# A change to a kernel

A Trainium2 kernel in raw Bass. Each change is traced through the code before it is run; then its result is given, and at the end why.

## The inputs

From the reference program:

~~~python
kernel_name = 'mk_xattn_ffn_d1_seqx_r8_2d0b1d'
~~~

The reference program's inputs, by name, type and shape:

~~~text
x: float32 [64, 64, 256]
ctx_2048: float32 [64, 64, 256]
_lenS2: int32 [64]
L0_xattn_w_q: float32 [256, 256]
L0_xattn_b_q: float32 [256]
L0_xattn_w_k: float32 [256, 256]
L0_xattn_b_k: float32 [256]
L0_xattn_w_v: float32 [256, 256]
L0_xattn_b_v: float32 [256]
L0_xattn_w_k_img: float32 [256, 256]
L0_xattn_b_k_img: float32 [256]
L0_xattn_w_v_img: float32 [256, 256]
L0_xattn_b_v_img: float32 [256]
L0_xattn_w_o: float32 [256, 256]
L0_xattn_b_o: float32 [256]
L0_xattn_g_q: float32 [256]
L0_xattn_g_k: float32 [256]
L0_xattn_g_k_img: float32 [256]
L0_ffn_gate_w: float32 [32, 256]
L0_ffn_Rg: float32 [128, 256]
L0_ffn_Ru: float32 [128, 256]
L0_ffn_Rd: float32 [128, 176]
L0_ffn_Ug: float32 [32, 128, 128]
L0_ffn_Cg: float32 [32, 176, 128]
L0_ffn_Uu: float32 [32, 128, 128]
L0_ffn_Cu: float32 [32, 176, 128]
L0_ffn_Ud: float32 [32, 128, 128]
L0_ffn_Cd: float32 [32, 256, 128]
L0_ffn_s_Rg: float32 [128, 256]
L0_ffn_s_Ug: float32 [128, 128]
L0_ffn_s_Cg: float32 [352, 128]
L0_ffn_s_Ru: float32 [128, 256]
L0_ffn_s_Uu: float32 [128, 128]
L0_ffn_s_Cu: float32 [352, 128]
L0_ffn_s_Rd: float32 [128, 352]
L0_ffn_s_Ud: float32 [128, 128]
L0_ffn_s_Cd: float32 [256, 128]
~~~

## The kernel

This version passes the check below. Parts that the changes do not touch are left out, as marked.

~~~python
from contextlib import ExitStack
import numpy as np
import concourse.bass as bass
from concourse import mybir
F32 = mybir.dt.float32
BF16 = mybir.dt.bfloat16
I32 = mybir.dt.int32
U32 = mybir.dt.uint32
ALU = mybir.AluOpType
ACT = mybir.ActivationFunctionType
AX = mybir.AxisListType
P = 128
BATCH, SEQ, DIM = 64, 64, 256
TOKENS = BATCH * SEQ
TILES = TOKENS // P
CH = DIM // P
HEADS, HD = 16, 16
PAIRS = HEADS // 2
GROUPS, GH = 2, 4
EXPERTS, TOPK = 32, 4
# ... lines 21 to 26 stand in the diff
SPAD = SCH * P
CAP = TOKENS + P
ETILES = (TOKENS * TOPK + EXPERTS * (P - 1)) // P + 1
DUMP = EXPERTS * CAP
FULL = TOKENS * TOPK // P
SPARE = ETILES - FULL
LN_EPS, RMS_EPS = 1e-5, 1e-6
ROW = DIM + 1
RAW = 2 * (RANK + INNER) + RANK + DIM
def live(i, n):
    return not isinstance(i, int) or 0 <= i < n
def past(i, k):
    return not isinstance(i, int) or i >= k
# ... lines 40 to 53 left out
def build(nc, a):
    ctx = ExitStack()
    with ctx:
        def sb(name, shape, dt=F32):
            return ctx.enter_context(nc.sbuf_tensor(name, shape, dt))
        def ps(name, shape):
            return ctx.enter_context(nc.psum_tensor(name, shape, F32))
# ... lines 61 to 68 left out
        ident = sb("ident", [P, P])
        tri = sb("tri", [P, P])
        ones = sb("ones", [P, P])
        tri_h = sb("tri_h", [P, P], BF16)
        ones_h = sb("ones_h", [P, P], BF16)
        headmask = sb("headmask", [P, GH])
        eiota = sb("eiota", [P, EXPERTS])
        ebase = sb("ebase", [P, EXPERTS])
        mhalf = sb("mhalf", [P, 2])
        wq = sb("wq", [P, CH, DIM])
        wkv = sb("wkv", [P, CH, 2 * DIM])
        wo = sb("wo", [P, CH, DIM])
        bq = sb("bq", [P, DIM])
        bk = sb("bk", [P, DIM])
        bo = sb("bo", [P, DIM])
        bv = sb("bv", [P, CH])
        gq = sb("gq", [P, CH])
# ... lines 86 to 92 stand in the diff
        down_w = sb("down_w", [P, EXPERTS, DIM])
        sup_w = sb("sup_w", [P, 2, SPAD])
        sdown_w = sb("sdown_w", [P, DIM])
# ... lines 96 to 108 stand in the diff
        def entries(engine, part, first, count, top, why):
            src = part[0:1, first:first + count] if isinstance(first, int) else part[0:1, bass.ds(first, count)]
            return nc.values_load_multi_w_load_instructions(
                src, engines=[engine], min_val=0, max_val=top, skip_runtime_bounds_check_because=why)[1]
        with ExitStack() as cx:
            def asb(name, shape, dt=F32):
                return cx.enter_context(nc.sbuf_tensor(name, shape, dt))
            def asem(name):
                return cx.enter_context(nc.semaphore(name))
            assert EXPERTS == TILES
            raw = asb("raw", [P, 2, RAW])
            o_ug, o_cg, o_uu, o_cu = 0, RANK, RANK + INNER, 2 * RANK + INNER
            o_ud, o_cd = 2 * (RANK + INNER), 2 * (RANK + INNER) + RANK
            sraw = asb("sraw", [P, 3 * RANK + 2 * SHARED + DIM])
            s_ug, s_cg, s_uu, s_cu = 0, RANK, RANK + SHARED, 2 * RANK + SHARED
            s_ud, s_cd = 2 * (RANK + SHARED), 2 * (RANK + SHARED) + RANK
# ... lines 125 to 172 left out
            s_ps = bank03[:, 0:GROUPS, :]
            kv_ps = bank03[:, 2, :]
            qkt_ps = bank03[:, 3, :].rearrange("p (c t) -> p c t", c=2 * CH)
            y_ps = bank4[:, DIM:2 * DIM]
            pt_ps = bank4[:, :].rearrange("p (c t) -> p c t", c=4)
            r_ps = bank5[:, 480:480 + EXPERTS]
            c_ps = bank5[:, 448:448 + EXPERTS]
            o_ps = bank5[:, 0:PAIRS * 2 * (HD + 1)].rearrange("p (g r d) -> p g r d", g=PAIRS, r=2)
            x2t_ps = bank6[:, 0:DIM]
            rgl_ps = bank6[:, 0:DIM + EXPERTS]
            xnt_ps = bank7[:, 0:DIM].rearrange("p (c t) -> p c t", c=CH)
            q_ps = bank7[:, 0:DIM]
            up_ps = bank7[:, 0:2 * INNER]
            down_ps = bank6[:, 0:DIM]
            ld_x, ld_ctx, ld_xres, v2_in, st_x1, st_x2t, sc_out = (
                [asem(f"{n}{k}") for k in range(2)]
                for n in ("ld_x", "ld_ctx", "ld_xres", "v2_in", "st_x1", "st_x2t", "sc_out"))
            ld_raw = [asem(f"ld_raw{k}") for k in range(2)]
            down_psum, down_kept, up_psum, up_kept = (asem(n) for n in ("down_psum", "down_kept", "up_psum", "up_kept"))
            st_fill = asem("st_fill")
            rows_done = asem("rows_done")
            ld_first, ld_next, ld_then, ld_shared = (
                asem(n) for n in ("ld_first", "ld_next", "ld_then", "ld_shared"))
# ... lines 196 to 201 stand in the diff
            xnt_psum, xnt_done, q_psum, kv_psum = (asem(n) for n in ("xnt_psum", "xnt_done", "q_psum", "kv_psum"))
            qb_done, kb_done, v_done, ssq_done, msq_done, rqk_done, kn_done = (
                asem(n) for n in ("qb_done", "kb_done", "v_done", "ssq_done", "msq_done", "rqk_done", "kn_done"))
            qkt_psum, ktm_done, s_psum, smax_done, ssub_done, prob_done = (
                asem(n) for n in ("qkt_psum", "ktm_done", "s_psum", "smax_done", "ssub_done", "prob_done"))
            pt_psum, pt0_done, pt1_done, o_psum, rsum_done, on_done, ot_psum, ot_done, y_psum, xrb_done, x1_done = (
                asem(n) for n in ("pt_psum", "pt0_done", "pt1_done", "o_psum", "rsum_done", "on_done", "ot_psum", "ot_done",
                                  "y_psum", "xrb_done", "x1_done"))
            ln2_st, ln2_mv, ln2_ve, ln2_rstd, xn2_done, x2t_psum, x2t_done = (
                asem(n) for n in ("ln2_st", "ln2_mv", "ln2_ve", "ln2_rstd", "xn2_done", "x2t_psum", "x2t_done"))
            rgu_psum, rgu_done, top_done, ntop_done, topi_done, topif_done, gexp_done, wden_done = (
                asem(n) for n in ("rgu_psum", "rgu_done", "top_done", "ntop_done", "topi_done",
                                  "topif_done", "gexp_done", "wden_done"))
            chosen_done, member_done, r_psum, rowof_done, picked_done, slotf_done, sloti_done, free_done = (
                asem(n) for n in ("chosen_done", "member_done", "r_psum", "rowof_done", "picked_done",
# ... lines 217 to 237 left out
            ld_no, found_done, found_psum = (asem(n) for n in ("ld_no", "found_done", "found_psum"))
            chain = asem("chain")
            def at_step(s, n):
                return isinstance(s, int) and s == n
            with nc.Block() as block:
                @block.sync
                def _(sp):
                    def constants(loads, done):
                        for tile, name in loads:
                            src = a[name].broadcast_to([P, DIM]) if name in ("bq", "bk", "bo") else a[name]
                            sp.dma_start(tile[:], src).then_inc(done, 16)
                    def body(s, ph):
                        i, b = s, ph % 2
                        if live(i, TILES):
                            if past(i, 2):
# ... lines 253 to 256 left out
                        if live(i, TILES):
                            if past(i, 2):
                                sp.wait_ge(kv_psum, i - 1)
                            src = ctx_t[i] if isinstance(i, int) else \
                                ctx_t[bass.ds(i, 1), :, :, :].rearrange("t p c k -> (t p) c k")
                            sp.dma_start(ctxt[:, b, :, :], src).then_inc(ld_ctx[b], 16)
# ... lines 263 to 265 left out
                        if live(i, TILES):
                            if past(i, 2):
# ... lines 268 to 274 left out
                        if live(i, TILES):
                            sp.wait_ge(v_done, i + 1)
                            if past(i, 2):
                                sp.wait_ge(o_psum, i - 1)
                            for n in range(2):
                                for r in range(2):
                                    sp.dma_start(v2[SEQ * r:SEQ * (r + 1), b, n, r, :, :],
                                                 v17[SEQ * n:SEQ * (n + 1), b, r, :, :]).then_inc(v2_in[b], 16)
                        i, b = s - 4, ph % 2
                        if live(i, TILES):
                            sp.wait_ge(x2t_done, i + 1)
                            sp.dma_start(at(xn2t_d, i), xn2t[:, b, :, :].rearrange("p c t -> p (c t)"))\
                                .then_inc(st_x2t[b], 16)
                        e, b = s, ph % 2
                        if live(e, EXPERTS):
                            if past(e, 2):
                                sp.wait_ge(up_psum, e - 1)
# ... lines 292 to 297 stand in the diff
                            sp.dma_start(srd_w[:, 0:2, :], a["srd"][0:2 * P].rearrange("(c p) r -> p c r", p=P))\
                                .then_inc(ld_shared, 16)
                            sp.dma_start(srd_w[0:SLAST, 2, :], a["srd"][2 * P:SHARED]).then_inc(ld_shared, 16)
                        if isinstance(s, int) and TILES <= s < TILES + 4:
                            n = SPARE * P // 4
                            k = s - TILES
                            sp.dma_start(xs_d[DUMP + k * n:DUMP + (k + 1) * n, :], a["spare"][k * n:(k + 1) * n])\
                                .then_inc(st_fill, 16)
# ... lines 306 to 311 stand in the diff
                        sp.wait_ge(st_x2t[k], 16 * TILES // 2)
                @block.tensor
                def _(pe):
                    def rank(s, ph):
                        i, b = s - 5, (ph - 5) % 2
                        if not live(i, TILES):
                            return
                        if live(s - 3, TILES):
                            pe.wait_ge(on_done, s - 2)
                        pe.wait_ge(member_done, i + 1)
                        nc.tensor.matmul(r_ps, tri_h[:, :], member[:, b, :], start=True, stop=True)
                        nc.tensor.matmul(c_ps, ones_h[:, :], member[:, b, :], start=True, stop=True).then_inc(r_psum, 1)
                    def p_turn(s, ph, r):
# ... lines 325 to 327 left out
                        if r == 0:
                            pe.wait_ge(prob_done, i + 1)
                            if past(i, 1):
# ... lines 331 to 333 left out
                        for k in range(4):
                            blk = 4 * r + k
                            m = nc.tensor.transpose(pt_ps[:, k, :], prob[:, b, blk, :], ident[:, :])
# ... lines 337 to 353 left out
                    def x_turn(s, ph):
# ... lines 355 to 360 left out
                        for c in range(CH):
                            m = nc.tensor.transpose(xnt_ps[:, c, :], xn1[:, b, c * P:(c + 1) * P], ident[:, :])
# ... lines 363 to 371 left out
                    def kv_in(s, ph):
# ... lines 373 to 377 left out
                        if past(i, 1):
# ... lines 379 to 384 left out
                    def qk_turn(s, ph):
# ... lines 386 to 390 left out
                        for c in range(CH):
                            nc.tensor.transpose(qkt_ps[:, c, :], qb[:, b, c * P:(c + 1) * P], ident[:, :])
                        for c in range(CH):
                            m = nc.tensor.transpose(qkt_ps[:, CH + c, :], kb[:, b, c * P:(c + 1) * P], ident[:, :])
                        m.then_inc(qkt_psum, 1)
                    def scores_ready(s, ph):
# ... lines 397 to 400 left out
                        if past(i, 1):
                            pe.wait_ge(ssub_done, i)
                    def scores(s, ph):
# ... lines 404 to 406 left out
                        for c in range(CH):
                            for n in range(2):
                                for g in range(GROUPS):
                                    feats = slice(64 * g, 64 * (g + 1))
# ... lines 411 to 414 left out
                    def x2_turn(s, ph):
# ... lines 416 to 419 left out
                        if past(i, 1):
# ... lines 421 to 423 left out
                        for c in range(CH):
                            m = nc.tensor.transpose(x2t_ps[:, c * P:(c + 1) * P], xn2[:, b, c * P:(c + 1) * P], ident[:, :])
# ... lines 426 to 434 left out
                    def o_turn(s, ph):
# ... lines 436 to 439 left out
                        for c in range(CH):
                            m = nc.tensor.transpose(pt_ps[:, c, :], on[:, b, c * P:(c + 1) * P], ident[:, :])
                        m.then_inc(ot_psum, 1)
                    def project(s, ph):
# ... lines 444 to 447 left out
                        for c in range(CH):
                            m = nc.tensor.matmul(y_ps, ot[:, b, c, :], wo[:, c, :], start=(c == 0), stop=(c == CH - 1))
                        m.then_inc(y_psum, 1)
                    def down_product(s, ph):
# ... lines 452 to 457 left out
                        nc.tensor.matmul(down_ps, raw[:, b, o_ud:o_ud + RANK], raw[:, b, o_cd:o_cd + DIM],
                                         start=True, stop=True).then_inc(down_psum, 1)
                    def up_products(s, ph):
# ... lines 461 to 465 left out
                        nc.tensor.matmul(up_ps[:, 0:INNER], raw[:, b, o_ug:o_ug + RANK],
                                         raw[:, b, o_cg:o_cg + INNER], start=True, stop=True)
                        nc.tensor.matmul(up_ps[:, INNER:2 * INNER], raw[:, b, o_uu:o_uu + RANK],
                                         raw[:, b, o_cu:o_cu + INNER], start=True, stop=True).then_inc(up_psum, 1)
                    def bias_product():
                        pe.wait_ge(set_up, 2 + CH)
                        pe.wait_ge(ld_then, 16 * len(loads_then))
                        for c in range(CH):
                            m = nc.tensor.matmul(bank4[:, 0:DIM], bv_cols[:, c, :], wo[:, c, :],
# ... lines 475 to 503 left out
                    for k in range(2):
                        m = nc.tensor.matmul(bank6[0:1, k * P:(k + 1) * P], found[:, k:k + 1],
                                             ident[:, :], start=True, stop=True)
                    m.then_inc(found_psum, 1)
                    pe.wait_ge(ld_shared, 4 * 16)
                    nc.tensor.matmul(bank03[:, 0, 0:SHARED], sraw[:, s_ug:s_ug + RANK], sraw[:, s_cg:s_cg + SHARED],
                                     start=True, stop=True)
                    nc.tensor.matmul(bank03[:, 1, 0:SHARED], sraw[:, s_uu:s_uu + RANK], sraw[:, s_cu:s_cu + SHARED],
                                     start=True, stop=True)
                    nc.tensor.matmul(bank03[:, 2, 0:DIM], sraw[:, s_ud:s_ud + RANK], sraw[:, s_cd:s_cd + DIM],
                                     start=True, stop=True).then_inc(sh_psum, 1)
                @block.scalar
                def _(act):
                    act.wait_ge(preset, 3)
                    def p_keep(s, ph, r, done):
# ... lines 519 to 522 left out
                        nc.scalar.activation(probt[:, b, 4 * r:4 * r + 4, :], pt_ps, ACT.Copy).then_inc(done, 1)
                    def body(s, ph):
# ... lines 525 to 527 left out
                        if live(i, TILES):
                            act.wait_ge(xnt_psum, i + 1)
                            nc.scalar.activation(xn1t[:, b, :, :], xnt_ps, ACT.Copy).then_inc(xnt_done, 1)
# ... lines 531 to 534 left out
                        if live(i, TILES):
                            act.wait_ge(qkt_psum, i + 1)
                            for c in range(CH):
                                nc.scalar.activation(qt[:, b, c, :], qkt_ps[:, c, :], ACT.Copy,
# ... lines 539 to 541 left out
                        if live(i, TILES):
                            kt = qkt_ps[:, CH:2 * CH, :].rearrange("p c (n k) -> p (c n) k", n=2)
                            for g in range(GH):
                                m = nc.scalar.activation(ktm[:, b, :, g, :], kt, ACT.Copy, scale=headmask[:, g:g + 1])
                            m.then_inc(ktm_done, 1)
                        p_keep(s, ph, 1, pt1_done)
                        if live(e, EXPERTS):
                            nc.scalar.activation(col(down_w, e), down_ps, ACT.Copy).then_inc(down_kept, 1)
                        i, b = s - 4, ph % 2
                        if live(i, TILES):
                            act.wait_ge(x2t_psum, i + 1)
                            if past(i, 2):
                                act.wait_ge(st_x2t[b], landed(i, 2, b) - 16)
                            nc.scalar.activation(xn2t[:, b, :, :].rearrange("p c t -> p (c t)"), x2t_ps,
                                                 ACT.Copy).then_inc(x2t_done, 1)
                        i, b = s - 1, (ph - 1) % 2
                        if live(i, TILES):
                            act.wait_ge(qb_done, i + 1)
                            if past(i, 1):
# ... lines 561 to 567 left out
                            if past(i, 2):
                                act.wait_ge(v2_in[b], landed(i, 2, b, 64) - 64)
                            nc.scalar.activation(
                                v17[:, b, :, :, 0:HD],
                                kv_ps[:, DIM:2 * DIM].rearrange("p (r g d) -> p r g d", r=2, g=PAIRS),
                                ACT.Copy).then_inc(v_done, 1)
                        i, b = s - 5, (ph - 5) % 2
                        if live(i, TILES):
# ... lines 576 to 581 left out
                            if past(i, 2):
                                act.wait_ge(sc_out[b], landed(i, 2, b, 64) - 64)
                            nc.scalar.activation(rgu[:, b, :, 0:DIM],
                                                 rgl[:, b, 0:DIM].unsqueeze(1).broadcast_to([P, TOPK, DIM]), ACT.Copy)
                            nc.scalar.activation(rgu[:, b, :, DIM:ROW].rearrange("p k o -> p (k o)"), col(names, i),
                                                 ACT.Copy).then_inc(rows_done, 1)
                        i, b = s - 3, (ph - 3) % 2
                        if live(i, TILES):
                            act.wait_ge(ot_psum, i + 1)
                            nc.scalar.activation(ot[:, b, :, :], pt_ps[:, 0:CH, :], ACT.Copy).then_inc(ot_done, 1)
# ... lines 592 to 595 left out
                        if live(i, TILES):
                            act.wait_ge(rgu_psum, i + 1)
                            if past(i, 2):
                                act.wait_ge(topi_done, i - 1)
                            nc.scalar.activation(rgl[:, b, :], rgl_ps, ACT.Copy).then_inc(rgu_done, 1)
                        if live(e, EXPERTS):
                            nc.scalar.activation(col(up_w, e), up_ps, ACT.Copy).then_inc(up_kept, 1)
# ... lines 603 to 609 left out
                def _(pool):
                    def scatter(s, ph, first, last):
# ... lines 612 to 614 left out
                        for k in range(first, last):
# ... lines 616 to 618 left out
                    def body(s, ph):
# ... lines 620 to 635 left out
                        if live(i, TILES):
                            if past(i, 2):
# ... lines 638 to 652 left out
                def _(dve):
# ... lines 654 to 664 left out
                    def slot_rows(s, ph):
# ... lines 666 to 669 left out
                        nc.vector.tensor_tensor(picked[:, b, :, :], chosen[:, b, :, :],
                                                rowof[:, b, :].unsqueeze(1).broadcast_to([P, TOPK, EXPERTS]),
                                                ALU.mult).then_inc(picked_done, 1)
# ... lines 673 to 675 left out
                        if past(i, 2):
# ... lines 677 to 695 left out
                    def norm1(s, ph):
                        i, b = s, ph % 2
                        if not live(i, TILES):
                            return
                        dve.wait_ge(ln1_rstd, i + 1)
                        nc.vector.tensor_scalar(xn1[:, b, :], xin[:, b, :], mean1[:, b, 0:1], rstd1[:, b, :],
                                                ALU.subtract, ALU.mult).then_inc(xn1_done, 1)
# ... lines 703 to 734 left out
                    def o_norm(s, ph):
# ... lines 736 to 742 left out
                        nc.vector.tensor_tensor(
                            ov, o_ps[:, :, :, 0:HD].rearrange("p g r d -> p (g r) d"),
                            rsum[:, b, :, :].rearrange("p g r -> p (g r)").unsqueeze(2).broadcast_to([P, HEADS, HD]),
                            ALU.mult).then_inc(on_done, 1)
                    def mean_square(s, ph):
# ... lines 748 to 751 left out
                        nc.vector.tensor_scalar(ssq[:, b, :], ssq[:, b, :], 1.0 / DIM, RMS_EPS, ALU.mult, ALU.add)\
                            .then_inc(msq_done, 1)
                    def k_norm(s, ph):
# ... lines 755 to 758 left out
                        nc.vector.tensor_scalar(kb[:, b, :], kb[:, b, :], rqk[:, b, 1:2], None, ALU.mult)\
                            .then_inc(kn_done, 1)
                    def gate_top(s, ph):
# ... lines 762 to 769 left out
                        nc.vector.tensor_scalar(ntop[:, b, :], top8[:, b, 0:1], -1.0, None, ALU.mult).then_inc(ntop_done, 1)
# ... lines 771 to 795 left out
                    def gate_weights(s, ph):
# ... lines 797 to 800 left out
                        nc.vector.scalar_tensor_tensor(out=wden[:, b, 0:1], in0=zsum[:, b, 0:1], scalar=1e-20,
                                                       in1=zsum[:, b, 1:2], op0=ALU.mult, op1=ALU.add)\
# ... lines 803 to 806 left out
                        nc.vector.tensor_scalar(col(weights, i), etop[:, b, :], wden[:, b, 1:2], None, ALU.mult)
                    def residual(s, ph):
# ... lines 809 to 813 left out
                        if past(i, 2):
                            dve.wait_ge(st_x1[b], landed(i, 2, b) - 16)
                        nc.vector.tensor_tensor(x1[:, b, :], y_ps, xrb[:, b, :], ALU.add).then_inc(x1_done, 1)
                        dve.wait_ge(x1_done, i + 1)
                        nc.vector.bn_stats(stats2[:, b, :], x1[:, b, :]).then_inc(ln2_st, 1)
                    def norm2(s, ph):
# ... lines 820 to 823 left out
                        nc.vector.tensor_scalar(xn2[:, b, :], x1[:, b, :], mean2[:, b, 0:1], rstd2[:, b, :],
                                                ALU.subtract, ALU.mult).then_inc(xn2_done, 1)
                    def set_up_biases():
                        dve.wait_ge(ld_next, 16 * len(loads_next))
                        nc.vector.tensor_tensor(gqk[:, :], gq[:, :], gk[:, :], ALU.mult).then_inc(set_up, 1)
                        dve.wait_ge(set_up, 1)
                        nc.vector.tensor_scalar(gqk[:, :], gqk[:, :], float(HD) ** -0.5, None, ALU.mult)\
                            .then_inc(set_up, 1)
                        for c in range(CH):
                            nc.vector.tensor_scalar(bv_cols[:, c, :], ones[:, :], bv[:, c:c + 1], None, ALU.mult)\
                                .then_inc(set_up, 1)
                    def body(s, ph):
                        if at_step(s, 1):
                            dve.wait_ge(ld_first, 16 * len(loads_first))
                        if at_step(s, 2):
                            set_up_biases()
                        if at_step(s, 3):
                            dve.wait_ge(ld_then, 16 * len(loads_then))
                            nc.vector.tensor_copy(tri_h[:, :], tri[:, :]).then_inc(halves_done, 1)
                            nc.vector.tensor_copy(ones_h[:, :], ones[:, :]).then_inc(halves_done, 1)
                            nc.vector.tensor_copy(free[:, :], ebase[:, :]).then_inc(free_done, 1)
                            dve.wait_ge(bias_psum, 1)
                            nc.vector.tensor_tensor(bo[:, :], bank4[:, 0:DIM], bo[:, :], ALU.add).then_inc(bo_done, 1)
# ... lines 847 to 857 stand in the diff
                            rank_keep(s, ph)
                        residual(s, ph)
                        choose(s, ph)
                        gate_weights(s, ph)
                        norm2(s, ph)
                        slot_rows(s, ph)
                    run(dve, body)
                    done = [0]
                    def step(ins):
                        ins.then_inc(chain, 1)
                        done[0] += 1
                        dve.wait_ge(chain, done[0])
# ... lines 870 to 872 left out
                    step(nc.vector.tensor_tensor(total_f[:, :], free[:, :], ebase[:, :], ALU.subtract))
# ... lines 874 to 876 left out
                    step(nc.vector.tensor_tensor_scan(ends[:, :], ones[:, 0:EXPERTS], tiles_f[:, :], 0.0,
                                                      ALU.mult, ALU.add))
                    step(nc.vector.tensor_tensor(over[:, :], ends[:, :], tile_no[:, 0:1].broadcast_to([P, EXPERTS]),
                                                 ALU.is_le))
                    step(nc.vector.tensor_tensor(skipped[:, :], over[:, :], tiles_f[:, :], ALU.mult))
# ... lines 882 to 884 left out
                    step(nc.vector.tensor_scalar(start[:, :], start[:, :], float(P), None, ALU.mult))
                    nc.vector.tensor_scalar(found[:, 0:1], owner[:, :], float(EXPERTS - 1), None, ALU.min)
                    step(nc.vector.scalar_tensor_tensor(out=row[:, :], in0=owner[:, :], scalar=float(CAP),
                                                        in1=start[:, :], op0=ALU.mult, op1=ALU.add))
# ... lines 889 to 891 left out
                    nc.vector.tensor_copy(table[:, 0, LOOK + FULL:LOOK + ETILES], eiota[0:1, :])
                    nc.vector.scalar_tensor_tensor(out=table[:, 1, LOOK + FULL:LOOK + ETILES], in0=tiles_f[0:1, :],
                                                   scalar=float(P), in1=ebase[0:1, :], op0=ALU.mult, op1=ALU.add)
                    dve.wait_ge(found_psum, 1)
                    step(nc.vector.tensor_copy(
                        table[:, :, LOOK:LOOK + FULL],
                        bank6[0:1, 0:2 * P].rearrange("p (c t) -> p c t", c=2)))
                    nc.vector.memset(sup_w[:, :, SHARED:SPAD], 0.0)
                    dve.wait_ge(sh_psum, 1)
                    nc.vector.tensor_copy(sup_w[:, 0, 0:SHARED], bank03[:, 0, 0:SHARED])
                    nc.vector.tensor_copy(sup_w[:, 1, 0:SHARED], bank03[:, 1, 0:SHARED])
                    step(nc.vector.tensor_copy(sdown_w[:, :], bank03[:, 2, 0:DIM]))
        with ExitStack() as cx:
            def esb(name, shape, dt=F32):
                return cx.enter_context(nc.sbuf_tensor(name, shape, dt))
            def esem(name):
                return cx.enter_context(nc.semaphore(name))
            RING, AHEAD = 4, 8
# ... lines 910 to 927 stand in the diff
             yo_done, name_done, fenced) = (esem(n) for n in (
# ... lines 929 to 935 stand in the diff
                if not isinstance(s, int) or s >= EXPERTS // 2:
                    return
                if s % GROUP == 0:
                    free_row[engine] = entries(engine, counts, first + s, GROUP, DUMP - P,
                                               "a region's base and at most TOKENS tokens")
                dst = xs_d[bass.ds(free_row[engine][s % GROUP], P), :].rearrange("(a b) d -> a (b d)", a=16)
                eng.dma_start(dst, a["tails"][first + s]).then_inc(tail_out[engine], 16)
            def run_experts(eng, body):
                pipeline(eng, 2 * AHEAD, N, N + LAG, AHEAD, body)
            DEPTH = 4
            x2t = esb("x2t", [P, DEPTH, CH, P])
            xr1 = esb("xr1", [P, DEPTH, DIM])
            rt = esb("rt", [P, 2, 2, P])
            sg = esb("sg", [P, 2, SCH, P])
            sh = esb("sh", [P, 2, SCH, P])
            srt = esb("srt", [P, 2, P])
            wts = esb("wts", [P, DEPTH, TOPK])
            got = esb("got", [P, DEPTH, TOPK, DIM])
            scaled = esb("scaled", [P, 2, 2, DIM])
            part = esb("part", [P, 2, 2, DIM])
            acc = esb("acc", [P, 2, 3, DIM])
            rt_ps = bank03[:, 0, 0:2 * P]
            g_ps = bank03[:, 1, 0:SPAD]
            u_ps = bank03[:, 2, 0:SPAD]
            srt_ps = bank03[:, 3, 0:P]
            sy_ps = [bank7[:, 0:DIM], bank6[:, 0:DIM]]
# ... lines 962 to 971 left out
            with nc.Block() as block:
                @block.sync
                def _(sp):
                    first = [None]
                    def expert(s, ph):
                        fill_tail(sp, mybir.EngineType.SP, s, 0)
                        i, b = s, ph % AHEAD
                        if live(i, N):
                            if b % RING == 0:
                                first[0] = entries(mybir.EngineType.SP, table[:, 1, :], i + LOOK, RING,
                                                   DUMP + (SPARE - 1) * P,
                                                   "clamped when the table was made")
                            if past(i, AHEAD):
                                sp.wait_ge(name_done, i - AHEAD + 1)
                            sp.dma_start(xg[:, b, :], xs_d[bass.ds(first[0][b % RING], P), :]).then_inc(ld_xg[b], 16)
# ... lines 987 to 989 left out
                    with sp.Fori(0, (N - FULL) // AHEAD) as g:
                        for u in range(AHEAD):
                            expert(g * AHEAD + (FULL + u), u)
                    def combine(s, ph):
                        i, b = s, ph % DEPTH
                        if live(i, TILES):
                            if past(i, DEPTH):
# ... lines 997 to 1000 left out
                        if live(i, TILES):
                            if past(i, DEPTH):
                                sp.wait_ge(sum_done, 3 * (i - DEPTH + 1))
                            sp.dma_start(xr1[:, b, :], at(x1_d, i)).then_inc(ld_x1[b], 16)
                            if isinstance(i, int) and i == 0:
                                for k in range(RING):
                                    sp.wait_ge(st_y[k], 16 * N // RING)
# ... lines 1008 to 1016 left out
                @block.tensor
                def _(pe):
                    owners = [None]
                    def expert(s, ph):
                        if ph % AHEAD == 0:
                            owners[0] = entries(mybir.EngineType.PE, table[:, 0, :], s - DOWN + LOOK,
                                                DOWN - UP + AHEAD, EXPERTS - 1,
                                                "clamped to the last expert when the table was made")
                        def weight(w, lag):
                            e = owners[0][DOWN - lag + ph % AHEAD]
                            return w[:, bass.ds(e, 1), :].rearrange("p e n -> p (e n)")
                        i, b = s - DOWN, (ph - DOWN) % 2
                        if live(i, N):
# ... lines 1030 to 1057 stand in the diff
                                             start=True, stop=True).then_inc(gu_psum, 1)
                        i = s - TURN
                        if live(i, N):
                            b = (ph - TURN) % AHEAD
                            pe.wait_ge(ld_xg[b], landed(i, AHEAD, b))
                            if past(i, 1):
                                pe.wait_ge(xgt_done, i)
                            for c in range(2):
                                m = nc.tensor.transpose(xgt_ps[:, c * P:(c + 1) * P],
                                                        xg[:, b, c * P:(c + 1) * P], ident[:, :])
                            m.then_inc(xgt_psum, 1)
                    run_experts(pe, expert)
                    def combine(s, ph):
                        i, b = s - 4, ph % 2
                        if live(i, TILES):
                            if past(i, 2):
# ... lines 1074 to 1093 left out
                                m = nc.tensor.matmul(u_ps[:, c * P:(c + 1) * P], sup_w[:, 1, c * P:(c + 1) * P],
                                                     rt[:, b, 1, :], start=True, stop=True)
                            m.then_inc(u_psum, 1)
                        i, b = s - 1, (ph - 1) % 2
                        if live(i, TILES):
                            d = (ph - 1) % DEPTH
                            pe.wait_ge(ld_x2t[d], landed(i, DEPTH, d))
                            for r in range(2):
                                for c in range(CH):
                                    m = nc.tensor.matmul(rt_ps[:, r * P:(r + 1) * P], srgu_w[:, c, r, :],
                                                         x2t[:, d, c, :], start=(c == 0), stop=(c == CH - 1))
                            m.then_inc(rt_psum, 1)
                    run_combine(pe, combine)
# ... lines 1107 to 1116 stand in the diff
                            nc.scalar.activation(gated[:, b, :], gu_ps[b][:, 0:INNER], ACT.Silu).then_inc(gated_done, 1)
                        i, b = s - TURN, (ph - TURN) % 2
                        if live(i, N):
                            act.wait_ge(xgt_psum, i + 1)
                            nc.scalar.activation(xgt[:, b, :, :].rearrange("p c t -> p (c t)"), xgt_ps, ACT.Copy)\
                                .then_inc(xgt_done, 1)
                    run_experts(act, expert)
                    def combine(s, ph):
                        i, b = s - 3, (ph - 3) % 2
                        if live(i, TILES):
                            act.wait_ge(srt_psum, i + 1)
                            nc.scalar.activation(srt[:, b, :], srt_ps, ACT.Copy).then_inc(srt_done, 1)
# ... lines 1129 to 1134 left out
                        if live(i, TILES):
                            act.wait_ge(rt_psum, i + 1)
                            nc.scalar.activation(rt[:, b, :, :].rearrange("p c t -> p (c t)"), rt_ps, ACT.Copy)\
# ... lines 1138 to 1140 left out
                def _(pool):
                    def expert(s, ph):
                        fill_tail(pool, mybir.EngineType.Pool, s, EXPERTS // 2)
                        i, b = s - LAG, (ph - LAG) % RING
                        if live(i, N):
                            if past(i, RING):
                                pool.wait_ge(fenced, i - RING + 1)
                            pool.wait_ge(yo_done, 2 * i + 2)
                            nc.gpsimd.tensor_tensor(fence[:, b:b + 1], ones[:, 0:1], ones[:, 0:1], ALU.mult)\
# ... lines 1150 to 1154 left out
                    def combine(s, ph):
                        i, b, d = s - 4, ph % 2, ph % DEPTH
                        if live(i, TILES):
                            pool.wait_ge(wts_done, i + 1)
                            pool.wait_ge(ld_got[d], landed(i, DEPTH, d))
                            nc.gpsimd.tensor_tensor(scaled[:, b, :, :], got[:, d, 0:2, :],
                                                    wts[:, d, 0:2].unsqueeze(2).broadcast_to([P, 2, DIM]), ALU.mult)\
                                .then_inc(scaled_done, 1)
                            if past(i, 2):
# ... lines 1164 to 1168 left out
                            pool.wait_ge(part_done, 2 * i + 1)
                            nc.gpsimd.tensor_tensor(part[:, b, 1, :], part[:, b, 0, :], xr1[:, d, :], ALU.add)\
                                .then_inc(part_done, 1)
                    run_combine(pool, combine)
                @block.vector
                def _(dve):
                    def expert(s, ph):
                        i, b = s - DOWN, (ph - DOWN) % 2
                        if live(i, N):
                            o = (ph - DOWN) % RING
                            dve.wait_ge(ye_psum, i + 1)
                            if past(i, RING):
                                dve.wait_ge(st_y[o], landed(i, RING, o) - 16)
# ... lines 1182 to 1196 stand in the diff
                            dve.wait_ge(xgt_psum, i + 1)
                            if past(i, AHEAD):
                                dve.wait_ge(yo_done, 2 * (i - AHEAD + 1))
                            nc.vector.tensor_copy(name_f[:, b, :], xg[:, b, DIM:ROW]).then_inc(name_done, 1)
                    run_experts(dve, expert)
                    def combine(s, ph):
                        i, b = s - 2, ph % 2
                        if live(i, TILES):
                            dve.wait_ge(sg_done, i + 1)
                            dve.wait_ge(u_psum, i + 1)
                            nc.vector.tensor_tensor(sh[:, b, :, :].rearrange("p c t -> p (c t)"), u_ps,
                                                    sg[:, b, :, :].rearrange("p c t -> p (c t)"), ALU.mult)\
                                .then_inc(sh_done2, 1)
                        i, b, d = s - 4, ph % 2, ph % DEPTH
                        if live(i, TILES):
                            if past(i, 2):
# ... lines 1213 to 1218 left out
                            for k in range(2):
                                dve.wait_ge(sum_done, 3 * i + k + 1)
                                nc.vector.scalar_tensor_tensor(
                                    out=acc[:, b, k + 1, :], in0=got[:, d, 2 + k, :], scalar=wts[:, d, 2 + k:3 + k],
                                    in1=acc[:, b, k, :], op0=ALU.mult, op1=ALU.add).then_inc(sum_done, 1)
                        i, b = s - 1, (ph - 1) % DEPTH
                        if live(i, TILES):
                            nc.vector.tensor_scalar(wts[:, b, :], col(weights, i), 1.0, None, ALU.mult)\
                                .then_inc(wts_done, 1)
                    run_combine(dve, combine)
def kernel(**inputs):
# ... lines 1230 to 1232 left out
    def rows(w):
# ... lines 1234 to 1236 left out
    def filler(first, tiles):
        f = np.zeros((tiles, P, ROW), np.float32)
        f[:, :, DIM] = TOKENS * TOPK + first * P + np.arange(tiles * P).reshape(tiles, P)
# ... lines 1240 to 1245 left out
    arrays = {
        "x": x,
        "ctxt": ctx.T.reshape(CH, P, TOKENS).transpose(1, 0, 2),
        "ident": np.eye(P, dtype=np.float32),
# ... lines 1250 to 1253 left out
        "ebase": np.tile(np.arange(EXPERTS, dtype=np.float32) * CAP, (P, 1)),
# ... lines 1255 to 1258 left out
        "wq": rows(get["xattn_w_q"]),
        "wkv": np.concatenate([rows(get["xattn_w_k_img"]), rows(wv)], axis=2),
        "wo": rows(get["xattn_w_o"]),
# ... lines 1262 to 1264 left out
        "rgu": np.concatenate([rows(get["ffn_Rg"]), rows(get["ffn_Ru"]), rows(get["ffn_gate_w"])], axis=2),
        "rd": get["ffn_Rd"].T.reshape(2, HALF, RANK).transpose(1, 0, 2),
        "srgu": np.stack([rows(get["ffn_s_Rg"]), rows(get["ffn_s_Ru"])], axis=2),
# ... lines 1268 to 1281 left out
~~~

## The check

Each version is built for the chip and then run in the instruction-level simulator with its race detector on. The run must end, and the outputs must be finite and agree with the reference within bounds. A version can fail by a data race, a semaphore race, a deadlock, NaN or inf, wrong values, a read of memory that it has not written, or a refusal by the build. The simulator fills memory that was never written with NaN and refuses most reads of bytes that still belong to an earlier tile.

## Change 1, to the kernel above

~~~diff
--- before.py
+++ after.py
@@ -21,6 +21,8 @@
 RANK = 128
 INNER = 176
 HALF = INNER // 2
+REST = 64
+MOST = INNER - REST
 SHARED = 2 * INNER
 SCH = 3
 SLAST = SHARED - 2 * P
@@ -86,7 +88,8 @@
         gk = sb("gk", [P, CH])
         gqk = sb("gqk", [P, CH])
         rgu_w = sb("rgu_w", [P, CH, DIM + EXPERTS])
-        rd_w = sb("rd_w", [HALF, 2, RANK])
+        rd_a = sb("rd_a", [MOST, 2, RANK])
+        rd_b = sb("rd_b", [P, RANK])
         srgu_w = sb("srgu_w", [P, CH, 2, RANK])
         srd_w = sb("srd_w", [P, SCH, RANK])
         up_w = sb("up_w", [P, EXPERTS, 2 * INNER])
@@ -96,13 +99,15 @@
         names = sb("names", [P, TILES, TOPK])
         weights = sb("weights", [P, TILES, TOPK])
         bank03 = ps("bank03", [P, 4, 512])
-        bank4, bank5, bank6, bank7 = (ps(f"bank{k}", [P, 512]) for k in range(4, 8))
+        bank4, bank5 = (ps(f"bank{k}", [P, 512]) for k in range(4, 6))
+        bank67 = ps("bank67", [P, 2, 512])
+        bank6, bank7 = bank67[:, 0, :], bank67[:, 1, :]
         loads_first = [(ident, "ident"), (wq, "wq"), (bq, "bq")]
         loads_next = [(wkv, "wkv"), (bk, "bk"), (gq, "gq"), (gk, "gk"), (headmask, "headmask"), (ones, "ones"),
                       (bv, "bv")]
         loads_then = [(wo, "wo"), (bo, "bo"), (rgu_w, "rgu"), (eiota, "eiota"), (tri, "tri"),
-                      (ebase, "ebase"), (names, "names"), (rd_w, "rd")]
-        LOOK = 11
+                      (ebase, "ebase"), (names, "names")]
+        LOOK = 12
         GROUP = 4
         table = sb("table", [1, 2, ETILES + 2 * LOOK + 2], I32)
         counts = sb("counts", [1, EXPERTS], I32)
@@ -196,6 +201,7 @@
             set_up = asem("set_up")
             bias_psum, bo_done = asem("bias_psum"), asem("bo_done")
             halves_done = asem("halves_done")
+            ld_rd = asem("ld_rd")
             sh_psum = asem("sh_psum")
             preset = asem("preset")
             ln1_st, ln1_mv, ln1_ve, ln1_rstd, xn1_done = (asem(n) for n in ("ln1_st", "ln1_mv", "ln1_ve", "ln1_rstd", "xn1_done"))
@@ -292,6 +298,12 @@
                             sp.dma_start(raw[:, b, :], at(a["raw"], e)).then_inc(ld_raw[b], 16)
                         if at_step(s, 0):
                             constants(loads_then, ld_then)
+                            low, high = a["rd"][:, 0, :], a["rd"][:, 1, :]
+                            for rows, src in ((rd_a[0:HALF, 0, :], low), (rd_a[HALF:MOST, 0, :], high[0:MOST - HALF]),
+                                              (rd_a[0:HALF - REST, 1, :], low[REST:HALF]),
+                                              (rd_a[HALF - REST:MOST, 1, :], high), (rd_b[0:REST, :], high[HALF - REST:HALF]),
+                                              (rd_b[REST:P, :], low[0:REST])):
+                                sp.dma_start(rows, src).then_inc(ld_rd, 16)
                         if at_step(s, TILES):
                             sp.dma_start(sraw[:, :], a["sraw"]).then_inc(ld_shared, 16)
                             sp.dma_start(srgu_w[:], a["srgu"]).then_inc(ld_shared, 16)
@@ -306,6 +318,7 @@
                     sp.dma_start(tile_no[:, :], a["tileno"]).then_inc(ld_no, 16)
                     run(sp, body)
                     sp.wait_ge(st_fill, 16 * 4)
+                    sp.wait_ge(ld_rd, 16 * 6)
                     sp.wait_ge(ld_shared, 4 * 16)
                     for k in range(2):
                         sp.wait_ge(st_x1[k], 16 * TILES // 2)
@@ -847,11 +860,11 @@
                         norm1_stats(s, ph)
                         norm1_mean(s, ph)
                         k_bias(s, ph)
+                        norm1(s, ph)
                         soft_max(s, ph)
                         mean_square(s, ph)
                         o_norm(s, ph)
                         soft(s, ph)
-                        norm1(s, ph)
                         k_norm(s, ph)
                         gate_top(s, ph)
                         if not live(s - 4, TILES):
@@ -910,18 +923,18 @@
             xg = esb("xg", [P, AHEAD, ROW])
             xgt = esb("xgt", [P, 2, 2, P])
             gated = esb("gated", [P, 2, INNER])
-            h = esb("h", [P, 2, INNER])
-            ht = esb("ht", [HALF, 2, 2, P])
-            rdt = esb("rdt", [P, 2, P])
+            h = esb("h", [P, 2, 2 * INNER])
+            ht = esb("ht", [P, 2, 3, P])
+            rdt = esb("rdt", [P, 2, 2, P])
             yo = esb("yo", [P, RING, DIM])
             name_f = esb("name_f", [P, AHEAD, 1])
             name_i = esb("name_i", [P, RING, 1], I32)
             fence = esb("fence", [P, RING])
             xgt_ps = bank03[:, 0, 0:2 * P]
-            ht_ps = [bank03[0:HALF, 1, 0:2 * P], bank7[0:HALF, 0:2 * P]]
+            ht_ps = bank03[:, 1, 0:3 * P].rearrange("p (c m) -> p c m", c=3)
             gu_ps = [bank03[:, 2 + k, 0:2 * INNER] for k in range(2)]
             y_ps = [bank4[:, 0:DIM], bank5[:, 0:DIM]]
-            rd_ps = bank6[:, 0:P]
+            rd_ps = bank67[:, :, 0:P]
             ld_xg = [esem(f"ld_xg{k}") for k in range(AHEAD)]
             st_y = [esem(f"st_y{k}") for k in range(RING)]
             (xgt_psum, xgt_done, gu_psum, gated_done, h_done, ht_psum, ht_done, rd_psum, rdt_done, ye_psum,
@@ -929,7 +942,7 @@
                  "xgt_psum", "xgt_done", "gu_psum", "gated_done", "h_done", "ht_psum", "ht_done", "rd_psum",
                  "rdt_done", "ye_psum", "yo_done", "name_done", "fenced"))
             N = ETILES
-            TURN, UP, HTURN, RDOWN, DOWN, LAG = 3, 5, 7, 9, 11, 12
+            TURN, UP, HTURN, RDOWN, DOWN, LAG = 3, 5, 8, 10, 12, 13
             tail_out = {mybir.EngineType.SP: esem("tail_out0"), mybir.EngineType.Pool: esem("tail_out1")}
             free_row = {}
             def fill_tail(eng, engine, s, first):
@@ -1030,28 +1043,35 @@
                             pe.wait_ge(rdt_done, i + 1)
                             if past(i, 2):
                                 pe.wait_ge(yo_done, 2 * (i - 1))
-                            nc.tensor.matmul(y_ps[b], rdt[:, b, :], weight(down_w, DOWN), start=True, stop=True)\
+                            nc.tensor.matmul(y_ps[b], rdt[:, (ph - DOWN) // 2 % 2, b, :], weight(down_w, DOWN), start=True, stop=True)\
                                 .then_inc(ye_psum, 1)
-                        i, b = s - RDOWN, (ph - RDOWN) % 2
-                        if live(i, N):
-                            pe.wait_ge(ht_done, i + 1)
-                            if past(i, 1):
+                        i, b = s - RDOWN, (ph - RDOWN) // 2 % 2
+                        if (ph - RDOWN) % 2 == 0 and live(i, N):
+                            pe.wait_ge(ht_done, i + 2)
+                            if past(i, 2):
                                 pe.wait_ge(rdt_done, i)
-                            for c in range(2):
-                                m = nc.tensor.matmul(rd_ps, rd_w[:, c, :], ht[:, b, c, :],
-                                                     start=(c == 0), stop=(c == 1))
-                            m.then_inc(rd_psum, 1)
-                        i, b = s - HTURN, (ph - HTURN) % 2
-                        if live(i, N):
-                            pe.wait_ge(h_done, i + 1)
-                            for c in range(2):
-                                m = nc.tensor.transpose(ht_ps[b][:, c * P:(c + 1) * P],
-                                                        h[:, b, c * HALF:(c + 1) * HALF], ident[:, :])
-                            m.then_inc(ht_psum, 1)
+                            for t in range(2):
+                                nc.tensor.matmul(rd_ps[:, t, :], rd_a[:, t, :], ht[0:MOST, b, t, :], start=True, stop=False)
+                            for t in range(2):
+                                rows = slice(REST * t, REST * (t + 1))
+                                m = nc.tensor.matmul(rd_ps[:, t, :], rd_b[rows, :], ht[rows, b, 2, :],
+                                                     start=False, stop=True)
+                            m.then_inc(rd_psum, 2)
+                        i, b = s - HTURN, (ph - HTURN) // 2 % 2
+                        if (ph - HTURN) % 2 == 0 and live(i, N):
+                            pe.wait_ge(h_done, i + 2)
+                            if past(i, 2):
+                                pe.wait_ge(ht_done, i)
+                            for t in range(2):
+                                first = (INNER + REST) * t
+                                nc.tensor.transpose(ht_ps[0:MOST, t, :], h[:, b, first:first + MOST], ident[:, :])
+                            nc.tensor.transpose(ht_ps[:, 2, :], h[:, b, MOST:INNER + REST], ident[:, :])                                .then_inc(ht_psum, 2)
                         i, b = s - UP, (ph - UP) % 2
                         if live(i, N):
                             w = weight(up_w, UP)
                             pe.wait_ge(xgt_done, i + 1)
+                            if past(i, 2):
+                                pe.wait_ge(h_done, i - 1)
                             nc.tensor.matmul(gu_ps[b][:, 0:INNER], xgt[:, b, 0, :], w[:, 0:INNER],
                                              start=True, stop=True)
                             nc.tensor.matmul(gu_ps[b][:, INNER:2 * INNER], xgt[:, b, 1, :], w[:, INNER:2 * INNER],
@@ -1107,10 +1127,10 @@
                 @block.scalar
                 def _(act):
                     def expert(s, ph):
-                        i, b = s - RDOWN, (ph - RDOWN) % 2
-                        if live(i, N):
-                            act.wait_ge(rd_psum, i + 1)
-                            nc.scalar.activation(rdt[:, b, :], rd_ps, ACT.Copy).then_inc(rdt_done, 1)
+                        i, b = s - RDOWN, (ph - RDOWN) // 2 % 2
+                        if (ph - RDOWN) % 2 == 0 and live(i, N):
+                            act.wait_ge(rd_psum, i + 2)
+                            nc.scalar.activation(rdt[:, b, :, :], rd_ps, ACT.Copy).then_inc(rdt_done, 2)
                         i, b = s - UP, (ph - UP) % 2
                         if live(i, N):
                             act.wait_ge(gu_psum, i + 1)
@@ -1182,15 +1202,15 @@
                             nc.vector.tensor_copy(yo[:, o, :], y_ps[b]).then_inc(yo_done, 1)
                             nc.vector.tensor_copy(name_i[:, o, :], name_f[:, (ph - DOWN) % AHEAD, :])\
                                 .then_inc(yo_done, 1)
-                        i, b = s - HTURN, (ph - HTURN) % 2
-                        if live(i, N):
-                            dve.wait_ge(ht_psum, i + 1)
-                            nc.vector.tensor_copy(ht[:, b, :, :].rearrange("p c t -> p (c t)"), ht_ps[b])\
-                                .then_inc(ht_done, 1)
+                        i, b = s - HTURN, (ph - HTURN) // 2 % 2
+                        if (ph - HTURN) % 2 == 0 and live(i, N):
+                            dve.wait_ge(ht_psum, i + 2)
+                            nc.vector.tensor_copy(ht[:, b, :, :], ht_ps).then_inc(ht_done, 2)
                         i, b = s - UP, (ph - UP) % 2
                         if live(i, N):
                             dve.wait_ge(gated_done, i + 1)
-                            nc.vector.tensor_tensor(h[:, b, :], gu_ps[b][:, INNER:2 * INNER], gated[:, b, :], ALU.mult)\
+                            k = INNER * ((ph - UP) % 2)
+                            nc.vector.tensor_tensor(h[:, (ph - UP) // 2 % 2, k:k + INNER], gu_ps[b][:, INNER:2 * INNER], gated[:, b, :], ALU.mult)\
                                 .then_inc(h_done, 1)
                         i, b = s - 4, (ph - 4) % AHEAD
                         if live(i, N):
~~~

### Trace

1. Hunks in order.
   - REST=64, MOST=112.
   - rd_w is replaced by rd_a [112,2,128] and rd_b [128,128].
   - bank6 and bank7 become views of bank67 [P,2,512].
   - "rd" leaves loads_then, and LOOK goes 11→12.
   - New semaphore ld_rd, six DMAs, and an SP wait for 96.
   - DVE norm1 moves ahead of soft_max.
   - h, ht and rdt become pair buffers. ht_ps is one slot in bank03 bank 1, and rd_ps spans banks 6 and 7.
   - HTURN, RDOWN, DOWN, LAG become 8, 10, 12, 13.
   - PE, ACT and DVE work in pairs with increments of 2. UP gains a wait on h_done.

2. Weight rows. a["rd"][:,0] holds features 0..87 and [:,1] holds 88..175. rd_a slot 0 takes low into rows 0..87 and high[0:24] into 88..111, so features 0..111. Slot 1 takes low[64:88] into rows 0..23 and high into 24..111, so features 64..175. rd_b rows 0..63 take high[24:88], features 112..175; rows 64..127 take low[0:64], features 0..63. Shapes agree in all six copies.

3. Do the transposes give matching features? h holds item 0 in columns 0..175 and item 1 in 176..351. t=0 reads 0:112, features 0..111 of item 0. t=1 begins at 240 and reads 240:352, features 64..175 of item 1. The middle reads 112:240: 64 columns of item 0 (112..175), then 64 of item 1 (0..63). These match rd_a[:,0], rd_a[:,1] and the halves of rd_b.

4. Who orders the new weights before their reader? Six increments of 16 make 96, and `sp.wait_ge(ld_rd, 16 * 6)` takes the full total before SP leaves the first block. The readers are in the second block. The waits on ld_then use len(loads_then), so they follow the shorter list.

5. Accumulation. rd_ps[:,0,:] lies in bank 6 and rd_ps[:,1,:] in bank 7. The two start=True matmuls are open together but in different banks, so neither clears the other's written bits (the Trainium skill, PSUM page: one start clears the whole 2 KiB bank over its quadrants). Each start=False matmul then adds over the same 128 columns. The K=64 row tiles start at 0 and 64, legal starts, and write different banks, so two row tiles of one tiling mode do not meet in a bank.

6. The DVE copy `ht[:, b, :, :], ht_ps` reads 128 partitions, yet slots 0 and 1 are transposed only into 0:112. Are partitions 112..127, columns 0..255 of bank 1, unwritten? The first block ends with `nc.tensor.matmul(bank03[:, 1, 0:SHARED], ...)` with M=128 and 352 columns, so they hold finite old numbers in the same tensor. Matmuls read only ht[0:MOST] for t=0,1, so the stale rows go nowhere. Slot 2 is full.

7. First trip. h items 0 and 1 are made at s=5 and 6. At s=8 PE waits h_done 2, writes ht_ps, ht_psum=2. DVE at s=8 waits 2, ht_done=2. At s=10 PE waits ht_done 2, rd_psum=2; ACT rdt_done=2. DOWN at s=12 waits 1 and at s=13 waits 2. s=10 also has HTURN i=2, which waits h_done 4 (item 3 at s=8) and ht_done 2. No wait needs a later step.

8. Slot reuse. h for item 2p is written at s=2p+5; pair p-2 was transposed at 2p+4, where DVE waited ht_psum 2p-2. ht pair p is written after ht_psum 2p+2, and PE issued RDOWN of p-2 at 2p+6, ahead of HTURN at 2p+8; matmuls complete in order. rdt pair p follows rd_psum from s=2p+10, while DOWN of pair p-2 ran at 2p+8 and 2p+9. `pe.wait_ge(h_done, i - 1)` frees gu_ps[b] and gated[b]. rd_ps is freed by rdt_done i, ht_ps by ht_done i.

9. Phases: (ph-UP)//2%2 has period 4 and divides AHEAD=8, so loop trips keep slots. DOWN reads rdt[(ph-12)//2%2, b], the same pair and member as RDOWN wrote.

10. name_f has 8 slots, written at s=i+4 and read at s=i+12. Item i+8 is written at that same s=i+12. DVE places DOWN first, and the name write waits yo_done 2(i+1), which both copies of item i meet. It is exactly tight but ordered.

11. Dynamic start. Steps appear to go dynamic at s=16. Pool has i=3 there, where past() reads true: the wait is fenced >= 0, which passes. DVE DOWN has i=4, the first legal value for its st_y wait.

12. Table. N=160 and the table holds 160+24+2=186 columns. PE reads from s-12+12, 15 entries; the last read begins at 168 and ends at 182. The largest index is 7+7=14. Lines that fill the margins are left out.

13. Last trip. Pair 158 goes through HTURN at 166, RDOWN at 168, DOWN at 170 and 171, and Pool at 172, inside N+LAG=173. N is even, so no half pair. Before combine, PE has waited ht_done 160, rdt_done 160 and h_done 160, so banks 1, 2, 3, 6 and 7 are free of their readers.

14. Operands. ACT reads [P,2,128] over two banks; the Trainium skill's advanced-details page allows several banks in one instruction. Output shape agrees. The increment of 2 on compute instructions is new in the printed code; the overview speaks of compute semaphores by 1, but states no refusal of 2. Each stream has one incrementing engine and waits fit its totals.

15. Space. Shared buffers come to about 105.6 KB per partition and those of the second scope to about 72 KB, well under 208 KiB. The first scope grows by only some 530 bytes; its total cannot be formed.

16. norm1 moved. It waits `ln1_rstd, i + 1` and writes xn1[b]. Its statistics are issued earlier in the step. Reuse of xn1[b] against PE's transpose of i-2 rests on an earlier wait; k_bias still stands before it, and its own lines are left out. Could the producer of ln1_rstd first wait in that step for mean_square or o_norm, now behind norm1? That producer is left out, so this stays open without a printed line for the fault.

17. Weighing. The pair pipeline closes everywhere in values, slots and banks. The riskiest new access is the DVE read of ht_ps partitions 112..127, closed by the shared product into bank03[:,1,0:SHARED]. What remains is a possible deadlock from moving norm1 and the increment by 2. The forecast is a pass.

Verdict before the run: it passes the check (chance of passing: 80 in 100).

### Result

The version passed the check. It also gave the right result on a Trainium2 chip.

## Why change 1 passed

A near version failed with a data race:

~~~text
PsumBankConflict: PSUM bank conflict (core 0): PE WRITE(bank03) and the earlier DVE READ(bank03) both use PSUM bank 2, partitions 0-31, and nothing orders them: the earlier instruction is DVE instruction #1028 and engine PE is only synchronized with DVE instructions through #1026.
Prior Instruction I-5683 : DVE TensorTensor wait:S[gated_done]>=1 out=[dt.float32@h_set:[[704, 128], [1, 176]]] in=[dt.float32@bank03_set+1200:[[2048, 128], [1, 176]], dt.float32@gated_set:[[352, 128], [1, 176]]] op=AluOpType.mult  update:S[h_done]++1
[cut]
~~~

From that version to this one:

~~~diff
--- before.py
+++ after.py
@@ -1071,4 +1071,6 @@
                             w = weight(up_w, UP)
                             pe.wait_ge(xgt_done, i + 1)
+                            if past(i, 2):
+                                pe.wait_ge(h_done, i - 1)
                             nc.tensor.matmul(gu_ps[b][:, 0:INNER], xgt[:, b, 0, :], w[:, 0:INNER],
                                              start=True, stop=True)
~~~

The easiest place to break was the reuse of `gu_ps[b]`. PE writes item i there at s = i+5, over the bank that DVE read for item i-2, so it needs h_done at i-1.

In the passing kernel HTURN was 7. PE waited `pe.wait_ge(h_done, i + 1)` at every step just before UP: h_done at s-6, exactly i-1 for UP.

This change makes HTURN 8 and runs it on even steps only. At an odd step the last such wait gave s-7, one short. `xgt_done` comes from ACT and does not order DVE's read. The added `pe.wait_ge(h_done, i - 1)` under `past(i, 2)` restores the order.

The near version lacks only those two lines. Its message names bank 2, a PE write and a DVE TensorTensor that waits gated_done>=1, which is item 0. The PE instruction is not printed. It is likely item 2's up product at s=7, before any HTURN; it needs h_done 1.

The deciding rule is in the message and in the Trainium skill's PSUM page: two engines on one bank and quadrant need an order.

The trace in hindsight. The forecast was right. Step 8 decided it: it named `pe.wait_ge(h_done, i - 1)` as what frees `gu_ps[b]` and `gated[b]`, but without the odd-step count that shows the wait is needed. The recount of steps 2 to 15 found no wrong number. Step 17 ranked the stale rows in `ht_ps` as the riskiest access, while the near version's run points to the reuse of `gu_ps`. Step 16 rested on the left-out producer of ln1_rstd; the pass settles that moving norm1 deadlocks nothing. Step 14's doubt over increments of 2 is settled in the simulator by the check and on the chip by the separate chip run.

To carry over. When a stage is delayed or made to run every second step, recount for odd and even steps which other buffers its waits protected, here a PSUM bank reused two items later on the same engine.
